# A change to a kernel

A Trainium2 kernel in Tile for eight cores. Each change is traced through the code before it is run; then its result is given, and at the end why.

## The inputs

From the reference program:

~~~python
kernel_name = 'mk_conv_preact_d2_conv_nchw1024_r4_b82f04'
~~~

The reference program's inputs, by name, type and shape, before any split over the cores:

~~~text
x: bfloat16 [16, 256, 16, 16]
L0_conv_cheb: bfloat16 [3, 256, 256]
L0_conv_Theta: bfloat16 [3, 16, 16]
L0_conv_W1: bfloat16 [16]
L0_conv_W2: bfloat16 [16, 16]
L0_conv_W3: bfloat16 [16]
L0_conv_b_s: bfloat16 [1, 256, 256]
L0_conv_V_s: bfloat16 [256, 256]
L0_conv_U1: bfloat16 [256]
L0_conv_U2: bfloat16 [16, 256]
L0_conv_U3: bfloat16 [16]
L0_conv_b_e: bfloat16 [1, 16, 16]
L0_conv_V_e: bfloat16 [16, 16]
L0_conv_tw: bfloat16 [16, 16, 1, 3]
L0_conv_tb: bfloat16 [16]
L0_conv_rw: bfloat16 [16, 16]
L0_conv_rb: bfloat16 [16]
L0_conv_gamma: bfloat16 [16]
L0_conv_beta: bfloat16 [16]
L1_conv_gate_w: bfloat16 [8, 256]
L1_conv_w1: bfloat16 [8, 256, 256]
L1_conv_w2: bfloat16 [8, 256, 256]
L1_conv_w3: bfloat16 [8, 256, 256]
~~~

## The kernel

This version passes the check below.

~~~python
from contextlib import ExitStack
from concourse import bass, mybir
F32 = mybir.dt.float32
F32R = mybir.dt.float32r
I32 = mybir.dt.int32
BF = mybir.dt.bfloat16
FP16 = mybir.dt.float16
ALU = mybir.AluOpType
AF = mybir.ActivationFunctionType
AX = mybir.AxisListType
NB = 2
def input_shard_spec():
    return {"x": (("core_a", "core_b", "hbm"), None, None, None)}
def kernel(tc, ins, outs):
    nc = tc.nc
    out = outs[0][:]
    L0 = lambda n: ins["L0_conv_" + n][:]
    L1 = lambda n: ins["L1_conv_" + n][:]
    V, S, G, T = nc.vector, nc.scalar, nc.gpsimd, nc.tensor
    with ExitStack() as es_:
        cp = es_.enter_context(tc.sbuf_pool(name="const", bufs=1))
        wp = es_.enter_context(tc.sbuf_pool(name="work", bufs=1))
        pp = es_.enter_context(tc.psum_pool(name="ps", bufs=1))
        es_.enter_context(tc.manual_schedule(engines={mybir.EngineType.Pool}))
        ordered = ExitStack()
        ordered.enter_context(tc.manual_schedule(engines={mybir.EngineType.PE, mybir.EngineType.Activation, mybir.EngineType.DVE}))
        def ct(shape, dt=F32, name=None):
            return cp.tile(shape, dt, name=name)
        def ps(shape, dt=F32, name="psa", tag="a"):
            return pp.tile(shape, dt, name=name, tag=tag, bufs=1 if tag[0] == "o" else 2)
        xs = ct([128, 4, 256], BF, "xs")
        xv = ins["x"][:].rearrange("b (c p) f t -> p b c (f t)", p=128)
        unat = ct([17, 256], BF, "unat")
        wsm = ct([16, 130], BF, "wsm")
        nc.sync.dma_start(out=xs[:, 0:2, :], in_=xv[:, 0])
        nc.scalar.dma_start(out=xs[:, 2:4, :], in_=xv[:, 1])
        nc.sync.dma_start(out=unat[0:1, :], in_=L0("U1").unsqueeze(0))
        nc.scalar.dma_start(out=unat[1:17, :], in_=L0("U2"))
        nc.sync.dma_start(out=wsm[:, 80:81], in_=L0("U3").unsqueeze(1))
        nc.scalar.dma_start(out=wsm[:, 64:80], in_=L0("W2"))
        nc.sync.dma_start(out=wsm[:, 81:82], in_=L0("W3").unsqueeze(1))
        nc.scalar.dma_start(out=wsm[:, 0:48].rearrange("f (k o) -> f k o", k=3), in_=L0("Theta").rearrange("k f o -> f k o"))
        nc.sync.dma_start(out=wsm[:, 48:64], in_=L0("rw").rearrange("o f -> f o"))
        nc.sync.dma_start(out=wsm[:, 82:130].rearrange("c (o d) -> c o d", d=3), in_=L0("tw")[:, :, 0, :].rearrange("o c d -> c o d"))
        ve_n = ct([16, 16], BF, "ve_n")
        nc.sync.dma_start(out=ve_n[:], in_=L0("V_e"))
        tbrb = ct([2, 16], BF, "tbrb")
        nc.sync.dma_start(out=tbrb[0:1, :], in_=L0("tb").unsqueeze(0))
        nc.sync.dma_start(out=tbrb[1:2, :], in_=L0("rb").unsqueeze(0))
        be_n = ct([16, 16], BF, "be_n")
        nc.sync.dma_start(out=be_n[:], in_=L0("b_e")[0])
        w1c = ct([16, 1], BF, "w1c")
        nc.sync.dma_start(out=w1c[:], in_=L0("W1").unsqueeze(1))
        bs_n = ct([128, 2, 256], BF, "bs_n")
        nc.sync.dma_start(out=bs_n[:], in_=L0("b_s")[0].rearrange("(c p) m -> p c m", p=128))
        vsT = ct([128, 2, 256], BF, "vsT")
        nc.sync.dma_start_transpose(out=vsT[:], in_=L0("V_s"))
        chb = ct([128, 6, 256], BF, "chb")
        nc.sync.dma_start(out=chb[:], in_=L0("cheb").rearrange("k (c p) n -> p (k c) n", p=128))
        gate_n = ct([8, 256], BF, "gate_n")
        nc.sync.dma_start(out=gate_n[:], in_=L1("gate_w"))
        gb = ct([128, 2, 16], BF, "gb")
        nc.sync.dma_start(out=gb[:, 0, :], in_=L0("gamma").unsqueeze(0).to_broadcast([128, 16]))
        nc.sync.dma_start(out=gb[:, 1, :], in_=L0("beta").unsqueeze(0).to_broadcast([128, 16]))
        w1T = ct([128, 2, 2048], BF, "w1T")
        w3T = ct([128, 2, 2048], BF, "w3T")
        w2T = ct([128, 2, 2048], BF, "w2T")
        for q in range(4):
            for dst, nm in ((w1T, "w1"), (w3T, "w3"), (w2T, "w2")):
                nc.sync.dma_start_transpose(
                    out=dst[:, :, q * 512 : (q + 1) * 512],
                    in_=L1(nm)[2 * q : 2 * q + 2].rearrange("e a b -> (e a) b"),
                )
        idf = ct([128, 128], F32, "idf")
        V.memset(idf[:], 1.0)
        wu = ct([128, 512], BF, "wu")
        V.memset(wu[:], 1.0)
        idb = ct([128, 128], BF, "idb")
        def warm(n, lhsT):
            pw = ps([128, 512], tag="c")
            for i in range(n):
                T.matmul(pw[:], lhsT=lhsT, rhs=wu[:], start=(i == 0), stop=(i == n - 1))
        warm(7, wu[:, 0:128])
        g16 = ct([128, 16, 8], F32, "g16")
        V.memset(g16[:], 1.0 / 16)
        rep = ct([16, 16, 8], BF, "rep")
        V.memset(rep[:], 1.0)
        mh = ct([128, 4], F32, "mh")
        V.memset(mh[:], -0.5)
        ones2 = ct([2, 128], BF, "ones2")
        V.memset(ones2[:], 1.0)
        G.affine_select(out=idf[:], in_=idf[:], pattern=[[-1, 128]], compare_op=ALU.is_equal, fill=0.0, base=0, channel_multiplier=1)
        G.affine_select(out=g16[:], in_=g16[:], pattern=[[-8, 16], [0, 8]], compare_op=ALU.is_ge, fill=0.0, base=0, channel_multiplier=1)
        G.affine_select(out=g16[:], in_=g16[:], pattern=[[8, 16], [0, 8]], compare_op=ALU.is_ge, fill=0.0, base=7, channel_multiplier=-1)
        G.affine_select(out=rep[:], in_=rep[:], pattern=[[-1, 16], [0, 8]], compare_op=ALU.is_equal, fill=0.0, base=0, channel_multiplier=1)
        g16f = g16[:].rearrange("p a b -> p (a b)")
        repf = rep[:].rearrange("a b c -> a (b c)")
        V.tensor_copy(idb[:], idf[:])
        m8 = ct([128, 8], F32, "m8")
        V.tensor_reduce(out=m8[:], in_=idf[:].rearrange("p (f t) -> p t f", t=8), axis=AX.X, op=ALU.add)
        sel = ct([128, 16], F32, "sel")
        V.tensor_reduce(out=sel[:], in_=idf[:].rearrange("p (f t) -> p f t", t=8), axis=AX.X, op=ALU.add)
        mk16 = ct([128, 2, 16], F32, "mk16")
        G.memset(mk16[:], 0.0)
        G.tensor_copy(mk16[:, 0, 0:8], m8[:])
        G.tensor_copy(mk16[:, 1, 8:16], m8[:])
        R = ct([16, 2, 16, 8], F32, "R")
        G.tensor_copy(R[:], idf[0:16, 0:16].rearrange("p (h t) -> p h t", h=2).unsqueeze(2).to_broadcast([16, 2, 16, 8]))
        def gn_coefs(st, n, name, tag="a", hook=None):
            V.tensor_tensor(out=st[:, :, :, 0], in0=st[:, :, :, 1], in1=st[:, :, :, 1], op=ALU.mult)
            pg = ps([128, n, 2, 3], tag=tag)
            T.matmul(pg[:], lhsT=g16f, rhs=st[:], start=True, stop=True)
            if hook is not None:
                hook()
            gm = ct([128, n, 3], F32, name + "gm")
            V.tensor_reduce(out=gm[:], in_=pg[:].rearrange("p n i v -> p n v i"), axis=AX.X, op=ALU.add)
            va = ct([128, n], F32, name + "va")
            V.tensor_tensor(out=va[:], in0=gm[:, :, 1], in1=gm[:, :, 1], op=ALU.mult)
            V.scalar_tensor_tensor(out=va[:], in0=gm[:, :, 2], scalar=1.0 / 128, in1=va[:], op0=ALU.mult, op1=ALU.subtract)
            V.scalar_tensor_tensor(out=va[:], in0=gm[:, :, 0], scalar=1e-5, in1=va[:], op0=ALU.add, op1=ALU.add)
            rs = ct([128, n], F32, name + "rs")
            G.tensor_tensor(out=rs[:], in0=va[:], in1=mh[:, 0:n], op=ALU.pow)
            nb = ct([128, n], F32, name + "nb")
            V.scalar_tensor_tensor(out=nb[:], in0=gm[:, :, 1], scalar=-1.0, in1=rs[:], op0=ALU.mult, op1=ALU.mult)
            return rs, nb
        st1 = ct([128, 4, 2, 3], F32, "st1")
        for q in range(4):
            V.bn_stats(out=st1[:, q].rearrange("p a b -> p (a b)"), in_=xs[:, q, :])
        pt = ps([128, 2, 128], BF, "pt", tag="m")
        for c in range(2):
            T.transpose(pt[:, c, 0:17], unat[:, c * 128 : (c + 1) * 128], idb[0:17, 0:17])
        ug = ct([128, 2, 17], F32, "ug")
        S.copy(ug[:], pt[:, :, 0:17])
        wd = ct([128, 128], BF, "wd")
        def hook():
            V.tensor_scalar(out=wd[:], in0=idf[:], scalar1=st1[:, 0, 0, 0:1], scalar2=None, op0=ALU.mult)
            warm(8, wd[:])
        rs1, nb1 = gn_coefs(st1, 4, "g1", hook=hook)
        xn = ct([128, 4, 2, 16, 8], F32, "xn")
        for q, hs, eng in ((0, slice(0, 2), V), (1, slice(0, 2), S), (2, slice(0, 2), V), (3, slice(0, 1), S), (3, slice(1, 2), V)):
            src = xs[:, q, :].rearrange("p (f h t) -> p h f t", f=16, h=2)[:, hs]
            if eng is V:
                V.tensor_scalar(out=xn[:, q, hs], in0=src, scalar1=rs1[:, q : q + 1], scalar2=nb1[:, q : q + 1], op0=ALU.mult, op1=ALU.add)
            else:
                S.activation(out=xn[:, q, hs], in_=src, func=AF.Identity, scale=rs1[:, q : q + 1], bias=nb1[:, q : q + 1])
        pr = ps([128, 160], tag="m")
        T.matmul(pr[:, 0:130], lhsT=repf, rhs=wsm[:], start=True, stop=True)
        rp = ct([128, 130], F32, "rp")
        V.tensor_copy(rp[:], pr[:, 0:130])
        w2r = rp[:, 64:80]
        w3r = rp[:, 81:82]
        u3I = ct([128, 8], F32, "u3I")
        G.tensor_scalar(out=u3I[:], in0=m8[:], scalar1=rp[:, 80:81], scalar2=None, op0=ALU.mult)
        tB = ct([128, 64, 8], F32R, "tB")
        G.tensor_tensor(out=tB[:], in0=rp[:, 0:64].unsqueeze(2).to_broadcast([128, 64, 8]), in1=m8[:].unsqueeze(1).to_broadcast([128, 64, 8]), op=ALU.mult)
        pt2 = ps([16, 64], BF, "pt2", tag="m")
        T.transpose(pt2[:, 0:16], ve_n[:], idb[0:16, 0:16])
        veT = ct([16, 16], F32, "veT")
        S.activation(out=veT[:], in_=pt2[:, 0:16], func=AF.Copy, scale=0.5)
        dg0 = ct([16, 17], F32, "dg0")
        G.tensor_copy(dg0[:, 0:16], idf[0:16, 0:16])
        G.tensor_copy(dg0[:, 16:17], w1c[:])
        Mc = ct([128, 2, NB, 48], F32, "Mc")
        G.memset(Mc[:], 0.0)
        idw = ct([128, 384], BF, "idw")
        G.memset(idw[:], 0.0)
        G.tensor_copy(idw[:, 128:256], idf[:])
        vsb = ct([128, 2, 256], F32R, "vsb")
        G.tensor_scalar(out=vsb[:], in0=vsT[:], scalar1=0.5, scalar2=None, op0=ALU.mult)
        eband = ct([128, 26], F32, "eband")
        G.memset(eband[:], 0.0)
        G.tensor_copy(eband[:, 9:17], m8[:])
        twB = ct([128, 2, 16, 16], F32R, "twB")
        twt = ct([128, 3, 2, 16, 16], F32, "twt")
        for dt in range(3):
            for h in range(2):
                o0 = 8 - 8 * h + dt
                G.tensor_tensor(
                    out=twt[:, dt, h],
                    in0=rp[:, 82:130].rearrange("p (o d) -> p o d", d=3)[:, :, dt : dt + 1].to_broadcast([128, 16, 16]),
                    in1=eband[:, o0 : o0 + 16].unsqueeze(1).to_broadcast([128, 16, 16]),
                    op=ALU.mult,
                )
        G.tensor_tensor(out=twt[:, 0], in0=twt[:, 0], in1=twt[:, 1], op=ALU.add)
        G.tensor_tensor(out=twB[:], in0=twt[:, 0], in1=twt[:, 2], op=ALU.add)
        idh = ct([128, 128], BF, "idh")
        G.tensor_scalar(out=idh[:], in0=idf[:], scalar1=0.5, scalar2=None, op0=ALU.mult)
        gbf = ct([128, 2, 16], F32, "gbf")
        G.tensor_scalar(out=gbf[:, 0, :], in0=gb[:, 0, :], scalar1=16.0, scalar2=None, op0=ALU.mult)
        G.tensor_copy(gbf[:, 1, :], gb[:, 1, :])
        xb = ct([128, 64, 16], F32, "xb")
        for b in range(NB):
            G.tensor_tensor(
                out=xb[:, 32 * b : 32 * b + 32],
                in0=xs[:, 2 * b : 2 * b + 2].rearrange("p c (o t) -> p (c o) t", t=16),
                in1=gbf[:, 1, :].unsqueeze(1).to_broadcast([128, 32, 16]),
                op=ALU.add,
            )
        X = ct([128, NB, 2, 2, 3, 128], F32R, "X")
        pys = {}
        tbr16 = ct([2, 16, 16], BF, "tbr16")
        V.tensor_copy(tbr16[:], tbrb[:].unsqueeze(2).to_broadcast([2, 16, 16]))
        tBf = tB[:].rearrange("p a b -> p (a b)")
        pxs = {}
        def th_pe(i, dummies=0):
            b, c, h = i // 4, (i // 2) % 2, i % 2
            px = ps([128, 512], tag=f"o{h}")
            for _ in range(dummies):
                T.matmul(px[:], lhsT=idb[:], rhs=wu[:], start=True, stop=True)
            T.matmul(px[:, 0:384], lhsT=xh[:, b, h, c * 128 : (c + 1) * 128], rhs=tBf[:, 0:384], start=True, stop=True)
            pxs[i] = px
        def th_cp(i, eng=None):
            b, c, h = i // 4, (i // 2) % 2, i % 2
            dst = X[:, b, c, h].rearrange("p a b -> p (a b)")
            if eng is V:
                V.tensor_copy(dst, pxs[i][:, 0:384])
            else:
                S.copy(dst, pxs[i][:, 0:384])
        def res_pe(b):
            for c in range(2):
                pys[b, c] = ps([128, 256], tag=f"o{c}")
                T.matmul(pys[b, c][:], lhsT=ones2[:], rhs=tbr16[:].rearrange("p a b -> p (a b)"), start=True, stop=False)
                for h in range(2):
                    T.matmul(
                        pys[b, c][:].rearrange("p (o t) -> p o t", t=16)[:, :, 8 * h : 8 * h + 8],
                        lhsT=xh[:, b, h, c * 128 : (c + 1) * 128], rhs=tB[:, 48:64, :], start=False, stop=False,
                    )
        xnf = xn[:].rearrange("p q h f t -> p q h (f t)")
        pP = ps([128, NB, 2, 17])
        for b in range(NB):
            for h in range(2):
                for c in range(2):
                    T.matmul(pP[:, b, h], lhsT=xnf[:, 2 * b + c, h], rhs=ug[:, c, 0:17], start=(c == 0), stop=(c == 1))
        xT = ct([128, NB, 2, 256], F32, "xT")
        xh = ct([128, NB, 2, 256], F32R, "xh")
        pTs = []
        def transposes(b):
            pT = ps([128, 2, 256], tag="c")
            for h in range(2):
                for c in range(2):
                    T.transpose(pT[:, h, c * 128 : (c + 1) * 128], xnf[:, b * 2 + c, h], idf[:])
            pTs.append(pT)
        transposes(0)
        Ps = ct([128, NB * 2, 17], F32, "Ps")
        S.copy(Ps[:], pP[:].rearrange("p b h j -> p (b h) j"))
        D = ct([128, 2, NB, 16], F32, "D")
        V.tensor_tensor(
            out=D[:],
            in0=mk16[:].unsqueeze(2).to_broadcast([128, 2, NB, 16]),
            in1=pP[:].rearrange("p b h j -> p h b j")[:, :, :, 0:1].to_broadcast([128, 2, NB, 16]),
            op=ALU.mult,
        )
        pG = ps([16, 2, NB, 16], tag="m")
        for h in range(2):
            T.matmul(pG[:, 1], lhsT=sel[:], rhs=D[:, h], start=(h == 0), stop=(h == 1))
        for b in range(NB):
            for h in range(2):
                T.matmul(pG[:, 0, b, h * 8 : h * 8 + 8], lhsT=Ps[:, 2 * b + h, 1:17], rhs=u3I[:], start=True, stop=True)
        transposes(1)
        S.copy(xh[:, 0], pTs[0][:])
        GL = ct([16, 2, NB, 16], F32, "GL")
        V.tensor_copy(GL[:], pG[:])
        V.tensor_copy(xT[:, 0], pTs[0][:])
        S.copy(xh[:, 1], pTs[1][:])
        pc = ps([16, NB, 16])
        for b in range(NB):
            T.matmul(pc[:, b], lhsT=be_n[:], rhs=idb[0:16, 0:16], start=True, stop=False)
            T.matmul(pc[:, b], lhsT=GL[:, 0, b], rhs=GL[:, 1, b], start=False, stop=True)
        pw = ps([128, 512], tag="o1")
        for i in range(2):
            T.matmul(pw[:], lhsT=idb[:], rhs=wu[:], start=(i == 0), stop=(i == 1))
        te = ct([16, NB, 16], F32, "te")
        S.activation(out=te[:], in_=pc[:], func=AF.Tanh, scale=0.5)
        pd = ps([16, NB, 16], tag="m")
        T.matmul(pd[:], lhsT=veT[:], rhs=te[:], start=True, stop=True)
        th_pe(0, 2)
        mx = ct([16, NB], F32, "mx")
        V.tensor_reduce(out=mx[:], in_=pd[:], axis=AX.X, op=ALU.max, negate=True)
        th_pe(1)
        ee = ct([16, NB, 16], F32, "ee")
        zz = ct([16, NB], F32, "zz")
        for b in range(NB):
            S.activation(out=ee[:, b], in_=pd[:, b], func=AF.Exp, bias=mx[:, b : b + 1], accum_out=zz[:, b : b + 1])
        rz = ct([16, NB], F32, "rz")
        V.reciprocal(rz[:], zz[:])
        dg = ct([16, NB, 17], F32, "dg")
        V.tensor_tensor(out=dg[:], in0=dg0[:].unsqueeze(1).to_broadcast([16, NB, 17]), in1=rz[:].unsqueeze(2).to_broadcast([16, NB, 17]), op=ALU.mult)
        V.tensor_copy(xT[:, 1], pTs[1][:])
        th_cp(0)
        p2 = ps([16, NB, 17])
        for b in range(NB):
            T.matmul(p2[:, b], lhsT=ee[:, b], rhs=dg[:, b], start=True, stop=True)
        EZ = ct([16, NB, 17], F32, "EZ")
        V.tensor_copy(EZ[:], p2[:])
        pe = ps([128, 2, NB, 17], tag="m")
        for h in range(2):
            T.matmul(pe[:, h], lhsT=R[:, h].rearrange("p f t -> p (f t)"), rhs=EZ[:], start=True, stop=True)
        th_pe(2, 1)
        V.tensor_tensor(
            out=Mc[:, :, :, 0:16].rearrange("p h b j -> p (h b) j"),
            in0=w2r.unsqueeze(1).to_broadcast([128, 4, 16]),
            in1=pe[:].rearrange("p h b j -> p (h b) j")[:, :, 16:17].to_broadcast([128, 4, 16]),
            op=ALU.mult,
        )
        S.activation(out=Mc[:, :, :, 32:48].rearrange("p h b j -> p (h b) j"), in_=pe[:].rearrange("p h b j -> p (h b) j")[:, :, 0:16], func=AF.Copy, scale=w3r)
        th_cp(1, V)
        lr = ct([16, NB, 2, 256], F32, "lr")
        th = ct([128, NB, 2, 256], F32R, "th")
        es = ct([128, NB, 2, 256], F32R, "es")
        dgz = ct([128, NB, 2, 128], F32R, "dgz")
        sm_ = ct([128, NB, 2], F32, "smx")
        sz = ct([128, NB, 2], F32, "sz")
        rZ = ct([128, NB, 2], F32, "rZ")
        A = ct([128, NB, 3, 2, 256], F32R, "A")
        sg = ct([128, NB, 2, 256], F32R, "sg")
        yr = ct([128, NB, 32, 16], F32, "yr")
        ysq = ct([128, NB, 32, 16], F32, "ysq")
        x1 = ct([128, 4, 256], F32, "x1")
        xg = ct([128, 2, NB, 256], F32, "xg")
        xgb = ct([128, 2, NB, 256], BF, "xgb")
        cbb = ct([128, NB, 2, 8], BF, "cbb")
        tg = ("a", "c")
        pfs, pSs, pEs, pos = {}, {}, {}, {}
        def pf_pe(b):
            pfs[b] = ps([48, 256], tag=tg[b])
            for h in range(2):
                T.matmul(pfs[b][:], lhsT=Mc[:, h, b], rhs=xT[:, b, h], start=(h == 0), stop=(h == 1))
        def pf_cp(b):
            S.copy(lr[:, b, 0], pfs[b][0:16, :])
            V.tensor_copy(lr[:, b, 1], pfs[b][32:48, :])
        def pq(b, c):
            pq_ = ps([128, 256], tag=tg[b])
            for n in range(2):
                T.matmul(pq_[:], lhsT=bs_n[:, n, c * 128 : (c + 1) * 128], rhs=idw[:, 128 - 128 * n : 384 - 128 * n], start=(n == 0), stop=False)
            T.matmul(pq_[:], lhsT=lr[:, b, 1, c * 128 : (c + 1) * 128], rhs=lr[:, b, 0], start=False, stop=True)
            S.activation(out=th[:, b, c], in_=pq_[:], func=AF.Tanh, scale=0.5)
        def S_pe(b, j):
            for kt in range(2):
                if j == 0:
                    pSs[b, kt] = ps([128, 256], tag=tg[b])
                T.matmul(pSs[b, kt][:], lhsT=vsb[:, j, kt * 128 : (kt + 1) * 128], rhs=th[:, b, j], start=(j == 0), stop=(j == 1))
        def S_max(b, kt):
            V.tensor_reduce(out=sm_[:, b, kt : kt + 1], in_=pSs[b, kt][:], axis=AX.X, op=ALU.max, negate=True)
        def S_exp(b, kt):
            S.activation(out=es[:, b, kt], in_=pSs[b, kt][:], func=AF.Exp, bias=sm_[:, b, kt : kt + 1], accum_out=sz[:, b, kt : kt + 1])
        def S_diag(b, kt):
            V.reciprocal(rZ[:, b, kt : kt + 1], sz[:, b, kt : kt + 1])
            V.tensor_scalar(out=dgz[:, b, kt], in0=idf[:], scalar1=rZ[:, b, kt : kt + 1], scalar2=None, op0=ALU.mult)
        def E_pe(b, kt):
            if kt == 0:
                pEs[b] = ps([128, 2, 256], tag="m")
            for mt in range(2):
                T.matmul(pEs[b][:, mt, kt * 128 : (kt + 1) * 128], lhsT=es[:, b, kt, mt * 128 : (mt + 1) * 128], rhs=dgz[:, b, kt], start=True, stop=True)
        def A_(b, k):
            V.tensor_tensor(out=A[:, b, k], in0=pEs[b][:], in1=chb[:, 2 * k : 2 * k + 2], op=ALU.mult)
        def conv(b, k, h):
            if k == 0:
                pos[b, h] = ps([128, 256], tag=tg[b])
            for mt in range(2):
                T.matmul(pos[b, h][:], lhsT=X[:, b, mt, h, k], rhs=A[:, b, k, mt], start=(k == 0 and mt == 0), stop=(k == 2 and mt == 1))
        def sg_(b, h):
            S.activation(out=sg[:, b, h], in_=pos[b, h][:], func=AF.Relu)
        def tw_pe(b, h):
            for c in range(2):
                T.matmul(pys[b, c][:], lhsT=sg[:, b, h, c * 128 : (c + 1) * 128], rhs=twB[:, h].rearrange("p a b -> p (a b)"), start=False, stop=(h == 1))
        def tail(b):
            s_ = ct([128, 32], F32, f"s{b}")
            m_ = ct([128, 32], F32, f"m{b}")
            ss = ct([128, 32], F32, f"ss{b}")
            hs = (slice(0, 16), slice(16, 32))
            S.activation(out=yr[:, b, hs[0]], in_=pys[b, 0][:].rearrange("p (o t) -> p o t", t=16), func=AF.Relu)
            V.tensor_scalar(out=yr[:, b, hs[1]], in0=pys[b, 1][:].rearrange("p (o t) -> p o t", t=16), scalar1=0.0, scalar2=None, op0=ALU.max)
            yield
            for c in range(2):
                S.activation(out=ysq[:, b, hs[c]], in_=yr[:, b, hs[c]], func=AF.Square)
                V.tensor_reduce(out=s_[:, hs[c]], in_=yr[:, b, hs[c]], axis=AX.X, op=ALU.add)
                yield
            G.tensor_scalar(out=m_[:], in0=s_[:], scalar1=1.0 / 16, scalar2=None, op0=ALU.mult)
            G.tensor_tensor(out=yr[:, b], in0=yr[:, b], in1=m_[:].unsqueeze(2).to_broadcast([128, 32, 16]), op=ALU.subtract)
            if b == 0:
                wd2 = ct([128, 128], BF, "wd2")
                G.tensor_scalar(out=wd2[:], in0=idf[:], scalar1=m_[:, 0:1], scalar2=None, op0=ALU.mult)
                pw2 = ps([128, 512], tag="m")
                for i in range(6):
                    T.matmul(pw2[:], lhsT=wd2[:], rhs=wu[:], start=(i == 0), stop=(i == 5))
            G.tensor_tensor(out=yr[:, b], in0=yr[:, b], in1=gbf[:, 0, :].unsqueeze(1).to_broadcast([128, 32, 16]), op=ALU.mult)
            va = ct([128, 32], F32, f"va{b}")
            V.tensor_tensor(out=va[:], in0=s_[:], in1=s_[:], op=ALU.mult)
            for c in range(2):
                V.tensor_reduce(out=ss[:, hs[c]], in_=ysq[:, b, hs[c]], axis=AX.X, op=ALU.add)
                yield
            V.scalar_tensor_tensor(out=va[:], in0=ss[:], scalar=16.0, in1=va[:], op0=ALU.mult, op1=ALU.subtract)
            yield
            V.tensor_scalar(out=va[:], in0=va[:], scalar1=0.0, scalar2=256e-5, op0=ALU.max, op1=ALU.add)
            yield
            r_ = ct([128, 32], F32, f"r{b}")
            t_ = ct([128, 32], F32, f"t{b}")
            V.tensor_scalar(out=r_[:].bitcast(I32), in0=va[:].bitcast(I32), scalar1=-0.5, scalar2=1597463007.0, op0=ALU.mult, op1=ALU.add)
            yield
            for it in range(2):
                V.scalar_tensor_tensor(out=t_[:], in0=r_[:], scalar=-0.5, in1=r_[:], op0=ALU.mult, op1=ALU.mult)
                yield
                V.tensor_tensor(out=t_[:], in0=t_[:], in1=va[:], op=ALU.mult)
                yield
                V.scalar_tensor_tensor(out=r_[:], in0=t_[:], scalar=1.5, in1=r_[:], op0=ALU.add, op1=ALU.mult)
                yield
            st2 = ct([128, 2, 2, 3], F32, f"st2{b}")
            x1q = [x1[:, 2 * b + c].rearrange("p (o t) -> p o t", t=16) for c in range(2)]
            for c in range(2):
                V.tensor_tensor(out=yr[:, b, hs[c]], in0=yr[:, b, hs[c]], in1=r_[:, hs[c]].unsqueeze(2).to_broadcast([128, 16, 16]), op=ALU.mult)
                yield
            for c in range(2):
                V.tensor_tensor(out=x1q[c], in0=yr[:, b, hs[c]], in1=xb[:, 32 * b + 16 * c : 32 * b + 16 * c + 16], op=ALU.add)
                yield
            for c in range(2):
                V.bn_stats(out=st2[:, c].rearrange("p a b -> p (a b)"), in_=x1[:, 2 * b + c])
                yield
            V.tensor_tensor(out=st2[:, :, :, 0], in0=st2[:, :, :, 1], in1=st2[:, :, :, 1], op=ALU.mult)
            yield
            pg = ps([128, 2, 2, 3], tag=tg[b])
            T.matmul(pg[:], lhsT=g16f, rhs=st2[:], start=True, stop=True)
            yield
            gm = ct([128, 2, 3], F32, f"gm{b}")
            V.tensor_reduce(out=gm[:], in_=pg[:].rearrange("p n i v -> p n v i"), axis=AX.X, op=ALU.add)
            yield
            vb = ct([128, 2], F32, f"vb{b}")
            V.tensor_tensor(out=vb[:], in0=gm[:, :, 1], in1=gm[:, :, 1], op=ALU.mult)
            yield
            V.scalar_tensor_tensor(out=vb[:], in0=gm[:, :, 2], scalar=1.0 / 128, in1=vb[:], op0=ALU.mult, op1=ALU.subtract)
            yield
            V.scalar_tensor_tensor(out=vb[:], in0=gm[:, :, 0], scalar=1e-5, in1=vb[:], op0=ALU.add, op1=ALU.add)
            yield
            rs = ct([128, 2], F32, f"rs{b}")
            G.tensor_tensor(out=rs[:], in0=vb[:], in1=mh[:, 0:2], op=ALU.pow)
            yield
            nb = ct([128, 2], F32, f"nb{b}")
            V.scalar_tensor_tensor(out=nb[:], in0=gm[:, :, 1], scalar=-1.0, in1=rs[:], op0=ALU.mult, op1=ALU.mult)
            S.activation(out=xgb[:, 0, b], in_=x1[:, 2 * b], func=AF.Identity, scale=rs[:, 0:1], bias=nb[:, 0:1])
            V.tensor_scalar(out=xgb[:, 1, b], in0=x1[:, 2 * b + 1], scalar1=rs[:, 1:2], scalar2=nb[:, 1:2], op0=ALU.mult, op1=ALU.add)
            yield
            for c in range(2):
                S.activation(out=xg[:, c, b], in_=x1[:, 2 * b + c], func=AF.Identity, scale=rs[:, c : c + 1], bias=nb[:, c : c + 1])
                yield
            pl = ps([128, 2, 8], tag=tg[b])
            for q in range(2):
                for c in range(2):
                    T.matmul(pl[:, q], lhsT=xg[:, c, b, q * 128 : (q + 1) * 128], rhs=gtT[:, c], start=(c == 0), stop=(c == 1))
            yield
            lg = ct([128, 2, 8], F32, f"lg{b}")
            V.tensor_copy(lg[:], pl[:])
            yield
            m8v = ct([128, 2, 8], F32, f"m8v{b}")
            for q in range(2):
                V.max(out=m8v[:, q], in_=lg[:, q])
            yield
            dlt = ct([128, 2], F32, f"dlt{b}")
            V.tensor_sub(dlt[:], m8v[:, :, 0], m8v[:, :, 1])
            S.activation(out=dlt[:], in_=dlt[:], func=AF.Tanh, scale=0.5)
            ge = ct([128, 2, 8], F32, f"ge{b}")
            V.tensor_tensor(out=ge[:], in0=lg[:], in1=m8v[:, :, 1:2].to_broadcast([128, 2, 8]), op=ALU.is_ge)
            e1 = ct([128, 2, 8], F32, f"e1{b}")
            V.tensor_tensor(out=e1[:], in0=lg[:], in1=m8v[:, :, 0:1].to_broadcast([128, 2, 8]), op=ALU.is_equal)
            yield
            V.scalar_tensor_tensor(out=e1[:], in0=e1[:], scalar=2.0, in1=ge[:], op0=ALU.mult, op1=ALU.subtract)
            yield
            V.tensor_tensor(out=e1[:], in0=e1[:], in1=dlt[:].unsqueeze(2).to_broadcast([128, 2, 8]), op=ALU.mult)
            yield
            V.tensor_tensor(out=cbb[:, b], in0=e1[:], in1=ge[:], op=ALU.add)
            yield
        cbB = ct([128, NB, 8, 256], BF, "cbB")
        ob = ct([128, NB, 512], BF, "ob")
        every = [ct([128, 8, 512], BF, "every0")]
        def moe(b, lag, defer=False):
            acc = [ps([128, 256], tag=f"o{c}") for c in range(2)]
            h0s, hhs = {}, {}
            def up(e):
                p1 = ps([128, 2, 256], tag="m")
                p3 = ps([128, 2, 256], tag="a")
                for pp_, ww in ((p1, w1T), (p3, w3T)):
                    for f in range(2):
                        for c in range(2):
                            T.matmul(pp_[:, f], lhsT=ww[:, c, e * 256 + f * 128 : e * 256 + f * 128 + 128], rhs=xgb[:, c, b], start=(c == 0), stop=(c == 1))
                gl = wp.tile([128, 2, 256], BF, name="gl", tag="gl", bufs=3)
                S.activation(out=gl[:], in_=p1[:], func=AF.Gelu)
                h0s[e] = wp.tile([128, 2, 256], BF, name="h0", tag="h0", bufs=5)
                V.tensor_tensor(out=h0s[e][:], in0=p3[:], in1=gl[:], op=ALU.mult)
            def combine(e):
                if e % 2 == 0:
                    pcb = ps([128, 2, 256], tag="m")
                    for j in range(2):
                        for q in range(2):
                            T.matmul(pcb[:, j, q * 128 : (q + 1) * 128], lhsT=cbb[:, b, q, e + j : e + j + 1].to_broadcast([128, 128]), rhs=idh[:], start=True, stop=True)
                    S.copy(cbB[:, b, e : e + 2], pcb[:])
                hhs[e] = wp.tile([128, 2, 256], BF, name="hh", tag=f"hh{b}", bufs=8 if defer else 3)
                V.tensor_tensor(out=hhs[e][:], in0=h0s[e][:], in1=cbB[:, b, e].unsqueeze(1).to_broadcast([128, 2, 256]), op=ALU.mult)
            def down(e, cs=(0,) if defer else (0, 1)):
                for c in cs:
                    for f in range(2):
                        T.matmul(acc[c][:], lhsT=w2T[:, f, e * 256 + c * 128 : e * 256 + c * 128 + 128], rhs=hhs[e][:, f], start=(e == 0 and f == 0), stop=(e == 7 and f == 1))
            for e in range(8):
                up(e)
                yield
                if e >= lag:
                    combine(e - lag)
                if e >= lag + 1:
                    down(e - lag - 1)
            for e in range(8 - lag, 8):
                combine(e)
                down(e - 1)
                yield
            down(7)
            for c in range(2):
                if defer and c:
                    for e in range(8):
                        down(e, cs=(1,))
                V.tensor_tensor(out=ob[:, b, c * 256 : c * 256 + 256], in0=acc[c][:], in1=x1[:, 2 * b + c], op=ALU.add)
                yield
        def take(gen, n):
            for _ in range(n):
                if next(gen, gen) is gen:
                    return False
            return True
        pf_pe(0)
        pf_cp(0)
        th_pe(3)
        pq(0, 0)
        pq(0, 1)
        th_cp(2)
        th_cp(3, V)
        S_pe(0, 0)
        S_pe(0, 1)
        pf_pe(1)
        th_pe(4)
        S_max(0, 0)
        S_max(0, 1)
        S_exp(0, 0)
        S_exp(0, 1)
        S_diag(0, 0)
        S_diag(0, 1)
        pf_cp(1)
        E_pe(0, 0)
        E_pe(0, 1)
        pq(1, 0)
        pq(1, 1)
        th_cp(4)
        th_pe(5)
        th_pe(6)
        A_(0, 0)
        th_cp(5)
        A_(0, 1)
        A_(0, 2)
        th_cp(6)
        th_pe(7)
        S_pe(1, 0)
        S_pe(1, 1)
        th_cp(7)
        for k in range(3):
            for h in range(2):
                conv(0, k, h)
            if k == 0:
                res_pe(0)
        S_max(1, 0)
        S_max(1, 1)
        S_exp(1, 0)
        S_exp(1, 1)
        sg_(0, 0)
        sg_(0, 1)
        tw_pe(0, 0)
        tw_pe(0, 1)
        S_diag(1, 0)
        S_diag(1, 1)
        t0 = tail(0)
        take(t0, 1)
        E_pe(1, 0)
        E_pe(1, 1)
        take(t0, 4)
        pre = ct([128, 1], F32, "pre")
        S.activation(out=pre[:], in_=es[:, 1, 1, 0:1], func=AF.Gelu)
        gtT = ct([128, 2, 8], F32, "gtT")
        pt3 = ps([128, 2, 16], BF, "pt3", tag="a")
        for c in range(2):
            T.transpose(pt3[:, c, 0:8], gate_n[:, c * 128 : (c + 1) * 128], idb[0:8, 0:8])
        S.copy(gtT[:], pt3[:, :, 0:8])
        take(t0, 9)
        A_(1, 0)
        for h in range(2):
            conv(1, 0, h)
        take(t0, 6)
        res_pe(1)
        A_(1, 1)
        for h in range(2):
            conv(1, 1, h)
        take(t0, 6)
        A_(1, 2)
        for h in range(2):
            conv(1, 2, h)
        take(t0, 2)
        sg_(1, 0)
        sg_(1, 1)
        tw_pe(1, 0)
        tw_pe(1, 1)
        ordered.close()
        take(t0, 100)
        with tc.high_priority():
            take(tail(1), 100)
        take(moe(0, 3), 100)
        ov = out.rearrange("(r b) (c p) h w -> b c p r (h w)", b=2, p=128)
        ev1 = [ct([128, 8, 256], BF, f"ev1{c}") for c in range(2)]
        with tc.collective(replica_groups=[list(range(8))], shared_outs=[every[0][:], ev1[0][:], ev1[1][:]], sems=3) as cc:
            cc.remote_dma_broadcast_einops(every[0][:], ob[:, 0], remote_sem=cc.sems[0], repeat="R p f -> S p R f")
            m1 = moe(1, 3, defer=True)
            take(m1, 12)
            cc.remote_dma_broadcast_einops(ev1[0][:], ob[:, 1, 0:256], remote_sem=cc.sems[1], repeat="R p f -> S p R f")
            take(m1, 100)
            cc.remote_dma_broadcast_einops(ev1[1][:], ob[:, 1, 256:512], remote_sem=cc.sems[2], repeat="R p f -> S p R f")
            cc.wait_inc(cc.sems[0], 16, acquire=[every[0][:]])
            for c in range(2):
                nc.sync.dma_start(out=ov[0, c], in_=every[0][:, :, c * 256 : (c + 1) * 256])
            for c in range(2):
                cc.wait_inc(cc.sems[1 + c], 16, acquire=[ev1[c][:]])
                nc.sync.dma_start(out=ov[1, c], in_=ev1[c][:])
~~~

## The check

Each version is built for the chip and then run in the instruction-level simulator with its race detector on. The run must end, and the outputs must be finite and agree with the reference within bounds. A version can fail by a data race, a semaphore race, a deadlock, NaN or inf, wrong values, a read of memory that it has not written, or a refusal by the build. The simulator fills memory that was never written with NaN and refuses most reads of bytes that still belong to an earlier tile. Tile gives a tile its slot at its first write; tiles of one tag take their slots in the order in which the code first writes them, while other ready work may be reordered; a deadlock over slots is found when the kernel is built.

## Change 1, to the kernel above

~~~diff
--- before.py
+++ after.py
@@ -276,7 +276,7 @@
         th_pe(0, 2)
         mx = ct([16, NB], F32, "mx")
         V.tensor_reduce(out=mx[:], in_=pd[:], axis=AX.X, op=ALU.max, negate=True)
-        th_pe(1)
+        th_pe(1, 1)
         ee = ct([16, NB, 16], F32, "ee")
         zz = ct([16, NB], F32, "zz")
         for b in range(NB):
@@ -295,7 +295,7 @@
         pe = ps([128, 2, NB, 17], tag="m")
         for h in range(2):
             T.matmul(pe[:, h], lhsT=R[:, h].rearrange("p f t -> p (f t)"), rhs=EZ[:], start=True, stop=True)
-        th_pe(2, 1)
+        th_pe(2, 2)
         V.tensor_tensor(
             out=Mc[:, :, :, 0:16].rearrange("p h b j -> p (h b) j"),
             in0=w2r.unsqueeze(1).to_broadcast([128, 4, 16]),
@@ -522,15 +522,15 @@
             return True
         pf_pe(0)
         pf_cp(0)
-        th_pe(3)
+        th_pe(3, 1)
         pq(0, 0)
         pq(0, 1)
         th_cp(2)
         th_cp(3, V)
         S_pe(0, 0)
         S_pe(0, 1)
+        th_pe(4)
         pf_pe(1)
-        th_pe(4)
         S_max(0, 0)
         S_max(0, 1)
         S_exp(0, 0)
@@ -538,42 +538,39 @@
         S_diag(0, 0)
         S_diag(0, 1)
         pf_cp(1)
+        th_pe(5)
         E_pe(0, 0)
         E_pe(0, 1)
-        pq(1, 0)
-        pq(1, 1)
+        res_pe(0)
         th_cp(4)
-        th_pe(5)
-        th_pe(6)
         A_(0, 0)
-        th_cp(5)
         A_(0, 1)
         A_(0, 2)
-        th_cp(6)
-        th_pe(7)
-        S_pe(1, 0)
-        S_pe(1, 1)
-        th_cp(7)
+        pq(1, 0)
+        th_cp(5)
         for k in range(3):
             for h in range(2):
                 conv(0, k, h)
-            if k == 0:
-                res_pe(0)
+        sg_(0, 0)
+        sg_(0, 1)
+        pq(1, 1)
+        tw_pe(0, 0)
+        tw_pe(0, 1)
+        S_pe(1, 0)
+        S_pe(1, 1)
+        t0 = tail(0)
+        take(t0, 1)
         S_max(1, 0)
+        take(t0, 1)
+        th_pe(6)
+        th_pe(7)
+        take(t0, 1)
         S_max(1, 1)
         S_exp(1, 0)
         S_exp(1, 1)
-        sg_(0, 0)
-        sg_(0, 1)
-        tw_pe(0, 0)
-        tw_pe(0, 1)
-        S_diag(1, 0)
-        S_diag(1, 1)
-        t0 = tail(0)
-        take(t0, 1)
-        E_pe(1, 0)
-        E_pe(1, 1)
-        take(t0, 4)
+        take(t0, 2)
+        th_cp(6)
+        th_cp(7)
         pre = ct([128, 1], F32, "pre")
         S.activation(out=pre[:], in_=es[:, 1, 1, 0:1], func=AF.Gelu)
         gtT = ct([128, 2, 8], F32, "gtT")
@@ -581,20 +578,27 @@
         for c in range(2):
             T.transpose(pt3[:, c, 0:8], gate_n[:, c * 128 : (c + 1) * 128], idb[0:8, 0:8])
         S.copy(gtT[:], pt3[:, :, 0:8])
-        take(t0, 9)
+        take(t0, 3)
+        S_diag(1, 0)
+        take(t0, 3)
+        S_diag(1, 1)
+        take(t0, 3)
+        E_pe(1, 0)
+        E_pe(1, 1)
+        res_pe(1)
+        take(t0, 8)
         A_(1, 0)
         for h in range(2):
             conv(1, 0, h)
-        take(t0, 6)
-        res_pe(1)
+        take(t0, 4)
         A_(1, 1)
         for h in range(2):
             conv(1, 1, h)
-        take(t0, 6)
+        take(t0, 2)
         A_(1, 2)
         for h in range(2):
             conv(1, 2, h)
-        take(t0, 2)
+        take(t0, 1)
         sg_(1, 0)
         sg_(1, 1)
         tw_pe(1, 0)
~~~

### Trace

1. The hunks, in the diff's order:
 - `th_pe(1, 1)`, `th_pe(2, 2)` and `th_pe(3, 1)` add one dummy matmul each into the `px` tiles, tags o1, o0 and o1.
 - `th_pe(4)` (o0) now precedes `pf_pe(1)` (tag c).
 - `th_pe(5)` (o1) moves ahead of `E_pe(0, ·)` (tag m).
 - `res_pe(0)` (tiles `pys[0,0]` on o0 and `pys[0,1]` on o1) moves ahead of `th_cp(4)`.
 - `pq(1, 0)` (tag c) moves behind `A_(0, 2)`, and `th_cp(5)` stands after it. `pq(1, 1)`, `S_pe(1, ·)` and the `sg_`/`tw_pe` of b=0 are re-sequenced.
 - `th_pe(6)` and `th_pe(7)` go after the first steps of `tail(0)`, and `th_cp(6)`, `th_cp(7)` after `S_exp(1, 1)`.
 - `S_diag(1, ·)`, `E_pe(1, ·)` and `res_pe(1)` move between pieces of the tail, and the `take` counts change.

2. PSUM slots. The helper gives `bufs=1 if tag[0] == "o" else 2`: a, c and m have two each, o0 and o1 one each, which is 8 banks. `px = ps([128, 512], tag=f"o{h}")` with `h = i % 2` puts even i on o0 and odd i on o1. `pys[b, c]` uses `o{c}`. So every new `px` or `pys` on o0/o1 needs the former occupant of that single slot to have had its last reader.

3. Queue order. `ordered.enter_context(tc.manual_schedule(engines={PE, Activation, DVE}))` is open from the start to `ordered.close()`, after `tw_pe(1, 1)`. The name and the hand-interleaved code show that these three engines keep the written order. The Trainium skill (the PSUM page) also states that the ScalarE queue is strict FIFO and that MATMULs start and complete in program order. Different engines can still run past one another, so a slot that is taken before its release is written is not by itself a fault. What matters is whether the release sits behind something on the waiting engine.

4. Dummy matmuls. In `th_pe(1, 1)` the dummy writes `px[:]` with start=True, then the real matmul writes `px[:, 0:384]` with start=True. Shapes are [128,128] by [128,512], one 2 KiB bank, bf16 operands already written. The real matmul overwrites columns 0 to 383, and `th_cp` reads only those. This closes.

5. The o tags for the first trips.
 - o0: `th_pe(0,2)`, read by `th_cp(0)`; then `th_pe(2,2)`, written after `th_cp(0)`, read by `th_cp(2)`; then `th_pe(4)`, after `th_cp(2)`.
 - o1: the warm tile `pw`, with no reader; `th_pe(1,1)`, read by `th_cp(1, V)`; `th_pe(3,1)`, after it, read by `th_cp(3, V)`; `th_pe(5)`, after that.
 Up to here each release is written ahead of the next claim.

6. `res_pe(0)`, the next claim. The new text reads: `th_pe(5)`, `E_pe(0, 0)`, `E_pe(0, 1)`, `res_pe(0)`, `th_cp(4)`, three `A_`, `pq(1, 0)`, `th_cp(5)`.
 At c=0, `pys[0,0]` needs o0, held by px 4, whose reader is `th_cp(4)`. That call has no eng argument, so it is `S.copy`. Does ACT reach it while PE waits? Ahead of it on ACT stand `S_exp(0, ·)` and the first half of `pf_cp(1)`. Their matmuls, `S_pe(0, ·)` and `pf_pe(1)`, precede `res_pe(0)` on PE, and `S_max` on DVE depends only on `S_pe`. ACT therefore copies px 4, o0 is freed, and the c=0 matmuls run.

7. `res_pe(0)` at c=1. `pys[0,1]` needs o1, held by px 5. The only reader of px 5 is `th_cp(5)`, again without an eng argument, so `S.copy(dst, pxs[5][:, 0:384])` on ACT.
 On ACT, what lies between `th_cp(4)` and `th_cp(5)`? The `A_` calls are DVE. `pq(1, 0)` ends with `S.activation(out=th[:, 1, 0], in_=pq_[:], func=AF.Tanh, scale=0.5)`, which is ACT and is written before `th_cp(5)`.
 That Tanh reads `pq_`, written by three PE matmuls of `pq(1, 0)`. These matmuls are written after `res_pe(0)` on PE.

8. The ring, link by link. On PE, the first matmul into `pys[0,1]` waits for o1, so for `th_cp(5)`. On ACT, `th_cp(5)` stands behind the Tanh of `pq(1, 0)`. The Tanh waits for the `pq(1, 0)` matmuls. On PE those stand behind the blocked matmul into `pys[0,1]`. Could px 5 be released some other way? `pxs[5]` has no other reader, and th_pe wrote it with real content for `X[:, 1, 0, 1]`. Could o1 have a second slot? `bufs=1` for tags starting with "o" rules it out. Could the Tanh and the copy swap? Activation is in the manual set until `ordered.close()`. Nothing opens the ring.

9. The old order as a cross-check: `pq(1, 0)` and `pq(1, 1)` came before `th_cp(4)`, `th_pe(7)` came after `th_cp(5)`, and `res_pe(0)` came after `th_cp(6)` and `th_cp(7)`. All of px 4 to 7 were read before `pys` was claimed, so no such ring existed there.

10. The rest, briefly. `th_pe(6)` and `th_pe(7)` claim o0/o1 after `take(t0, 1)`, whose step reads both `pys[0, c]` (Relu and max), so the claim is legal. `res_pe(1)` follows `th_cp(6)` and `th_cp(7)`. `conv(0, ·)` needs X for i = 0..3, all copied before. `conv(1, ·)` needs i = 4..7, copied before `A_(1, 0)`.

11. Further reads. `pre` reads `es[:, 1, 1]` after `S_exp(1, 1)`. `E_pe(1, ·)` follows both `S_diag(1, ·)`. `gtT` is written before the tail reaches `pl`. The `take` counts reach 5, as before, by the point of `pre`, and the tail is drained later by `take(t0, 100)`. No race or unwritten read shows up.

12. Weighing. The only fault found is the ring of step 8, and it holds on every schedule that keeps the written order of PE and Activation. It is met at the fifth px tile, before any output exists. The remaining doubt is whether the manual scheduling leaves ACT room to issue `th_cp(5)` ahead of the Tanh; the printed lines speak against it. The forecast is a deadlock over the o1 slot, found when the kernel is built.

Verdict before the run: it deadlocks (chance of passing: 7 in 100).

### Result

The version deadlocked.

~~~text
concourse.bass_interp.DeadlockException: Deadlock detected!
Tile psa_430 (needed by I-431, InstMatmult from kernel.py::222) is waiting for a slot of tag 'o1' of pool 'ps' (bufs=1); all of that tag's slots are held by psa_419.
If the tiles on a line above must be live at the same time, raise bufs= for their tag or give some of them another tag.
Core 0, ins I-432, InstMatmult from kernel.py::224 deadlocked waiting for instruction I-431, InstMatmult from kernel.py::222 to start in instruction I-432
Core 0, ins I-433, InstMatmult from kernel.py::224 deadlocked waiting for instruction I-432, InstMatmult from kernel.py::224 to start in instruction I-433
Core 0, ins I-433, InstMatmult from kernel.py::224 deadlocked waiting for instruction I-431, InstMatmult from kernel.py::222 to start in instruction I-433
Core 0, ins I-439, InstMatmult from kernel.py::334 deadlocked waiting for instruction I-433, InstMatmult from kernel.py::224 to start in instruction I-439
Core 0, ins I-440, InstMatmult from kernel.py::334 deadlocked waiting for instruction I-439, InstMatmult from kernel.py::334 to start in instruction I-440
Core 0, ins I-441, InstMatmult from kernel.py::335 deadlocked waiting for instruction I-440, InstMatmult from kernel.py::334 to start in instruction I-441
Core 0, ins I-442, InstActivation from kernel.py::336 deadlocked waiting for instruction I-441, InstMatmult from kernel.py::335 to complete in instruction I-442
Core 0, ins I-443, InstTensorCopy from kernel.py::218 deadlocked waiting for instruction I-442, InstActivation from kernel.py::336 to start in instruction I-443
Core 0, ins I-445, InstMatmult from kernel.py::360 deadlocked waiting for instruction I-441, InstMatmult from kernel.py::335 to start in instruction I-445
Core 0, ins I-446, InstMatmult from kernel.py::360 deadlocked waiting for instruction I-445, InstMatmult from concourse/kernel
~~~

## Trying a fix

Step 8 found it: psa_430 is `pys[0,1]`, blocked at line 222 (I-431); psa_419 is px 5. Tanh I-442 (line 336) waits for I-441, and copy I-443 (line 218) stands behind it. `th_cp(5)` must precede `pq(1, 0)`; this keeps the early `res_pe(0)`.

~~~diff
--- before.py
+++ after.py
@@ -547,6 +547,6 @@
         A_(0, 1)
         A_(0, 2)
+        th_cp(5)
         pq(1, 0)
-        th_cp(5)
         for k in range(3):
             for h in range(2):
~~~

ACT now reaches `th_cp(5)` right after `th_cp(4)`, and both read px tiles whose matmuls precede `res_pe(0)` on PE, so o0 and o1 are freed. Later claims were recounted: px 6 and 7 follow the reads of `pys[0, c]`, `res_pe(1)` follows their copies, and tags a, c and m find read tiles. No tile is added. The remaining risk is a hidden fault in the re-ordered tail, which looks small. Chance of passing: 90 in 100.

The patched version passed the check.

The run confirms that the ring is gone, and the check found no second fault behind it; the patched version was not run on a chip. The patch cures the fault and keeps the early `res_pe(0)`. It gives up only the Tanh of `pq(1, 0)` ahead of the copy on Activation. "`th_cp(5)` must precede `pq(1, 0)`" is too strong: with `res_pe(0)` moved behind `pq(1, 0)`, the old order of those two could stay.

## Why change 1 failed

The deciding rule is in the code: `bufs=1 if tag[0] == "o" else 2` gives `o1` one slot, and `manual_schedule` holds PE and Activation to the written order. The read that frees the slot may therefore not stand behind work that PE holds back behind the next claim. Before change 1 both `pq(1, ·)` calls and `th_cp(5)` came before `res_pe(0)`, which protected these lines.

On a chip. The build stops while the instructions are being ordered, so no program exists and nothing reaches a chip.

The trace in hindsight. The forecast was right, and by the real cause; steps 7 and 8 decided it.

Step 12 is false where it says "met at the fifth px tile": the holder is px 5, the sixth tile counted from px 0, and the blocked claim is `pys[0, 1]`.

The first result settles step 12's doubt: Activation does not issue `th_cp(5)` ahead of the Tanh. The patched version passed, which bears out steps 10 and 11, where no other fault was found in the re-sequenced tail. No step rested on left-out lines.

To carry over. When a tile claim, or the read that frees its slot, is moved in manually ordered code, find that reader and check that neither it nor anything ahead of it on its engine needs, directly or through another engine, work queued behind the claim. With one slot per tag, that reader is the last one of the tile before.
